# A change to a kernel

A Trainium2 kernel in raw Bass. Each change is traced through the code before it is run; then its result is given, and at the end why.

## The inputs

From the reference program:

~~~python
kernel_name = 'mk_adaln_d1_jaxref_r4_58890e'
_drawn_inputs = setup_inputs
def setup_inputs(seed: int=0):
    np.random.seed(seed)
    _w = jnp.asarray
    def _L0_attn_setup():
        import jax, jax.numpy as jnp
        import numpy as np
        B, T, EMB, HEADS = (4, 512, 256, 16)
        CHUNK = EMB // HEADS
        key = jax.random.key(seed)
        kx, kq, kk, kv, ku = jax.random.split(key, 5)
        s = CHUNK ** (-0.5)
        return {'x': jax.random.normal(kx, (B, T, EMB), jnp.float32), 'Wq': jax.random.normal(kq, (CHUNK, CHUNK), jnp.float32) * s, 'Wk': jax.random.normal(kk, (CHUNK, CHUNK), jnp.float32) * s, 'Wv': jax.random.normal(kv, (CHUNK, CHUNK), jnp.float32) * s, 'Wu': jax.random.normal(ku, (EMB, EMB), jnp.float32) * EMB ** (-0.5), 'bu': jnp.zeros((EMB,), jnp.float32)}
    _L0_attn_in = _L0_attn_setup()
    def _L0_ffn_setup():
        import jax, jax.numpy as jnp
        import numpy as np
        E = 16
        K = 4
        NG = 4
        TG = 2
        SCALE = 2.5
        NORM_TOPK = True
        H = 256
        I = 128
        SH_I = I * 2
        B, S = (2, 512)
        key = jax.random.key(seed)
        ks = jax.random.split(key, 9)
        def w(k, shape, fan_in):
            return jax.random.normal(k, shape, jnp.float32) * (1.0 / np.sqrt(fan_in))
        return {'hidden_states': jax.random.normal(ks[0], (B, S, H), jnp.float32), 'gate_w': w(ks[1], (E, H), H), 'gate_bias': jnp.zeros((E,), jnp.float32), 'Wg': w(ks[2], (E, I, H), H), 'Wu': w(ks[3], (E, I, H), H), 'Wd': w(ks[4], (E, H, I), I), 'Ws_g': w(ks[5], (SH_I, H), H), 'Ws_u': w(ks[6], (SH_I, H), H), 'Ws_d': w(ks[7], (H, SH_I), SH_I)}
    _L0_ffn_in = _L0_ffn_setup()
    _L0_c = _w((lambda *s: np.random.randn(*s).astype(np.float32) * 0.05)(1, 256))
    _L0_wmod = _w((lambda *s: np.random.randn(*s).astype(np.float32) * 0.05)(256, 6 * 256) * 256 ** (-0.5))
    _d = {'L0_attn_x': _L0_attn_in['x'], 'L0_attn_Wq': _L0_attn_in['Wq'], 'L0_attn_Wk': _L0_attn_in['Wk'], 'L0_attn_Wv': _L0_attn_in['Wv'], 'L0_attn_Wu': _L0_attn_in['Wu'], 'L0_attn_bu': _L0_attn_in['bu'], 'L0_ffn_gate_w': _L0_ffn_in['gate_w'], 'L0_ffn_gate_bias': _L0_ffn_in['gate_bias'], 'L0_ffn_Wg': _L0_ffn_in['Wg'], 'L0_ffn_Wu': _L0_ffn_in['Wu'], 'L0_ffn_Wd': _L0_ffn_in['Wd'], 'L0_ffn_Ws_g': _L0_ffn_in['Ws_g'], 'L0_ffn_Ws_u': _L0_ffn_in['Ws_u'], 'L0_ffn_Ws_d': _L0_ffn_in['Ws_d'], 'L0_c': _L0_c, 'L0_wmod': _L0_wmod}
    _x0 = _d['L0_attn_x']
    _d['L0_attn_x'] = jax.random.normal(jax.random.fold_in(jax.random.key(seed), 1), (1, 4096, 256), dtype=_x0.dtype)
    del _x0
    return _d
def setup_inputs(seed=0):
    import zlib
    import numpy as np
    out = dict(_drawn_inputs(seed))
    spreads = {'L0_attn_bu': (0.0, 0.1), 'L0_ffn_gate_bias': (0.0, 0.1)}
    factors = {}
    for name, (base, spread) in spreads.items():
        noise = np.random.default_rng([zlib.crc32(name.encode()), seed]).standard_normal(out[name].shape)
        drawn = base * np.exp(spread * noise) if base else spread * noise
        out[name] = jnp.asarray(drawn.astype(out[name].dtype))
    for name, factor in factors.items():
        out[name] = (out[name] * factor).astype(out[name].dtype)
    return out
~~~

## The kernel

This version passes the check below. Parts that the changes do not touch are left out, as marked.

~~~python
from contextlib import ExitStack
import concourse.bass as bass
from concourse import mybir
F32 = mybir.dt.float32
F32R = mybir.dt.float32r
BF16 = mybir.dt.bfloat16
ALU = mybir.AluOpType
ACT = mybir.ActivationFunctionType
AX_X = mybir.AxisListType.X
P = 128
T = 4096
D = 256
H = 16
C = D // H
NS = D // P
NT = T // P
BW = 512
NB = T // BW
TPB = BW // P
# ... lines 20 to 27 left out
E = 16
# ... lines 29 to 32 left out
I = 128
U = E + 2
WU = 2 * NS * I + D
# ... lines 36 to 40 left out
def prepare(nc, t, d):
    with ExitStack() as ctx:
        def sb(name, shape, dt):
            return ctx.enter_context(nc.sbuf_tensor(name, shape, dt))
        def sem(name):
            return ctx.enter_context(nc.semaphore(name))
        QKR = 4
        wmod = sb("wmod", [P, NS, 6 * D], F32)
# ... lines 49 to 53 left out
        hT = t["h2"]
        xn = sb("xn", [P, 2, TPB, D], F32)
        stats = sb("stats", [P, NT, 6], F32)
        mv = sb("mv", [P, NT, 2], F32)
        ve = sb("ve", [P, NT], F32)
        rstd = sb("rstd", [P, NT], F32)
        half = sb("half", [P, NT], F32)
        grow = sb("grow", [1, 2 * D], F32)
        gtmp = sb("gtmp", [1, 3, D], F32)
        burow = sb("burow", [1, D], F32)
# ... lines 64 to 67 left out
        tp = [ctx.enter_context(nc.psum_tensor(f"tp{i}", [P, BW], F32)) for i in range(2)]
        qk = [ctx.enter_context(nc.psum_tensor(f"qk{i}", [P, BW], F32)) for i in range(QKR)]
        modp = ctx.enter_context(nc.psum_tensor("modp", [P, BW], F32))
# ... lines 71 to 76 left out
        s_grow, s_bc, s_ve, s_rstd, s_xn = sem("ga_row"), sem("ga_bcast"), sem("ve"), sem("rstd"), sem("xn")
        s_tp, s_hT, s_wbd = sem("transposed"), sem("hT_ready"), sem("wbd_ready")
        s_qk, s_p1, s_r, s_p2, s_p3 = sem("qk_psum"), sem("part1"), sem("rest"), sem("part2"), sem("part3")
        GT = NT // 4
        chunks = [(b, s, w) for b in range(NB) for s in range(NS) for w in range(2)]
        with nc.Block() as block:
            @block.sync
            def _(sp):
# ... lines 85 to 91 left out
                for which in ("qs", "ks"):
                    for k in range(3):
                        sp.dma_start(d[which][k, D:HPAD * C, :], t["qst"][0][0:C, :]).then_inc(s_zero, 16)
# ... lines 95 to 102 left out
            def _(pool):
# ... lines 104 to 110 left out
                link(pool.memset(t["identf"][:, :], 0.0))
                link(pool.affine_select(out=t["identf"][:, :], in_=t["identf"][:, :], compare_op=ALU.not_equal,
# ... lines 113 to 125 left out
                link(pool.memset(t["v"][:, :, D:HPAD * C], 0.0))
# ... lines 127 to 147 left out
            def _(dve):
# ... lines 149 to 154 left out
                link(dve.tensor_copy(t["identb"][:, :], t["identf"][:, :]))
                link(dve.tensor_tensor(t["sel"][:, :], t["identf"][:, 0:32], t["identf"][:, 32:64], ALU.add))
                link(dve.tensor_tensor(t["sel"][:, :], t["sel"][:, :], t["identf"][:, 64:96], ALU.add))
                link(dve.tensor_tensor(t["sel"][:, :], t["sel"][:, :], t["identf"][:, 96:128], ALU.add))
                dve.wait_ge(s_wr, 16 * 3 * P // C)
                scale = float(D) ** -0.25
# ... lines 161 to 172 left out
                def gates():
                    floor_gate(t["mod"][:, 10:12], gbt)
                    link(dve.tensor_copy(t["gb"][:, :], gbt[:, 0, :]))
                    link(dve.tensor_copy(gtmp[:, 0, :], modp[0:1, 16:16 + D]))
                    floor_gate(gtmp[:, 0, :], gtmp)
                    link(dve.tensor_copy(grow[:, 0:D], gtmp[:, 0, :]))
                    dve.wait_ge(s_bu, 16)
                    dve.tensor_tensor(grow[:, D:2 * D], gtmp[:, 0, :], burow[:, :], ALU.mult).then_inc(s_mod, 1)
# ... lines 181 to 187 left out
                def statistics(g):
# ... lines 189 to 193 left out
                    for i in ts:
                        ins = dve.bn_aggr(mv[:, i, :], stats[:, i, :])
                    link(ins)
                    dve.tensor_scalar(ve[:, ts[0]:ts[-1] + 1], mv[:, ts[0]:ts[-1] + 1, 1], EPS, None,
                                      ALU.add).then_inc(s_ve, 1)
                def normalised(b):
                    dve.wait_ge(s_rstd, b // 2 + 1)
                    if b >= 2:
                        dve.wait_ge(s_tp, NS * (b - 1))
                    for i in range(TPB * b, TPB * (b + 1)):
                        dve.tensor_scalar(xn[:, b % 2, i % TPB, :], t["x"][:, i, :], mv[:, i, 0:1], rstd[:, i:i + 1],
                                          ALU.subtract, ALU.mult).then_inc(s_xn, 1)
# ... lines 206 to 214 left out
                normalised(0)
                statistics(1)
                normalised(1)
                gates()
                for b in range(NB):
                    if b % 2 == 0 and b // 2 + 2 < 4:
                        statistics(b // 2 + 2)
                    if b + 2 < NB:
                        normalised(b + 2)
# ... lines 224 to 227 left out
            def _(act):
# ... lines 229 to 235 left out
                def modulated(b):
                    for s in range(NS):
                        act.wait_ge(s_tp, NS * b + s + 1)
                        act.activation(hT[:, b, s, :], tp[s][:, :], ACT.Identity,
                                       scale=t["mod"][:, 2 + s:3 + s], bias=t["mod"][:, s:s + 1]).then_inc(s_hT, 1)
                def part2(c):
                    i = c % QKR
                    act.wait_ge(s_r, c + 1)
                    act.activation(parts[:, i, 1, :], rest[:, i, :], ACT.Copy).then_inc(s_p2, 1)
                modulated(0)
                for c, (b, s, w) in enumerate(chunks):
                    i = c % QKR
                    if c % 4 == 0 and b + 1 < NB:
                        modulated(b + 1)
# ... lines 250 to 252 left out
                    act.activation(parts[:, i, 0, :], qk[i][:, :], ACT.Copy).then_inc(s_p1, 1)
# ... lines 254 to 257 left out
            def _(pe):
# ... lines 259 to 264 left out
                for s in range(NS):
                    ins = pe.matmul(modp[0:1, 16:16 + D], scol[:, s:s + 1], wmod[:, s, 2 * D:3 * D],
# ... lines 267 to 270 left out
                def turn(b):
                    pe.wait_ge(s_xn, TPB * (b + 1))
                    for s in range(NS):
                        if b:
                            pe.wait_ge(s_hT, NS * (b - 1) + s + 1)
                        for i in range(TPB):
                            ins = pe.transpose(tp[s][:, i * P:(i + 1) * P],
                                               xn[:, b % 2, i, s * P:(s + 1) * P], t["identf"][:, :])
                        ins.then_inc(s_tp, 1)
                turn(0)
                for c, (b, s, w) in enumerate(chunks):
                    if c % 4 == 0:
                        if b + 1 < NB:
                            turn(b + 1)
# ... lines 285 to 292 left out
UNITS = [(slot, j, k) for slot in (0, 1) for j in range(NB) for k in range(TPB * (j + 1))]
# ... lines 294 to 302 left out
def schedule():
    ahead = [job for j in range(LEAD) for job in tile_jobs(0, j)]
    pair = [job for slot, j in [(0, j) for j in range(LEAD, NB)] + [(1, j) for j in range(NB)] +
# ... lines 306 to 319 left out
    for i, job in enumerate(ahead):
        maxima(job, -MT_LAG)
        if i % 3 == 2 and i // 3 < NT // 2:
            events.append(("VP", i // 3))
    assert len(ahead) // 3 >= NT // 2
# ... lines 325 to 328 left out
    for s in range(NU + WRAP):
# ... lines 330 to 341 left out
        if k == TPB * NB - 1:
# ... lines 343 to 366 left out
    def wait(self, name, mark=None):
# ... lines 368 to 380 left out
def attend(nc, t, d):
    with ExitStack() as ctx:
        def sb(name, shape, dt):
            return ctx.enter_context(nc.sbuf_tensor(name, shape, dt))
        NP = 8
        prob = sb("prob", [P, NP, BW], F32)
        mx = sb("mx", [P, M_SLOTS, TPB, NB // SW], F32)
# ... lines 388 to 393 left out
        S = [ctx.enter_context(nc.psum_tensor(f"S{i}", [P, SW * BW], F32)) for i in range(S_SLOTS)]
        ST = [ctx.enter_context(nc.psum_tensor(f"ST{i}", [P, BW], F32)) for i in range(ST_SLOTS)]
        O = ctx.enter_context(nc.psum_tensor("O", [P, BW], F32))
        M = ctx.enter_context(nc.psum_tensor("M", [P, BW], F32))
# ... lines 398 to 400 left out
        q = {n: ctx.enter_context(nc.semaphore("at_" + n)) for n in names}
        s_vp, s_vc = ctx.enter_context(nc.semaphore("vp_full")), ctx.enter_context(nc.semaphore("v_copied"))
        qst, kst, vpad = t["qst"], t["kst"], t["vpad"]
        prologue, turn = schedule()
        def run(eng, section, over=()):
# ... lines 406 to 413 left out
            with eng.Fori(0, H // 2) as pair:
                part(turn, pair * 2)
# ... lines 416 to 424 left out
        with nc.Block() as block:
# ... lines 426 to 437 left out
            def _(pe):
                read = []
                mrow = {}
                def section(events, led, _):
# ... lines 442 to 444 left out
                    for kind, e in events:
# ... lines 446 to 464 left out
                        elif kind == "VP":
                            if e >= ST_SLOTS:
                                pe.wait_ge(s_vc, e - ST_SLOTS + 1)
                            for i in range(2):
                                n = 2 * e + i
                                for s in range(NS):
                                    ins = pe.matmul(ST[e % ST_SLOTS][:, i * D + s * P:i * D + (s + 1) * P],
                                                    t["h2"][:, n // TPB, s, n % TPB * P:(n % TPB + 1) * P],
# ... lines 473 to 485 left out
                        elif kind == "ST":
# ... lines 487 to 489 left out
                            if s == 0:
                                pe.wait_ge(s_vc, NT // 2)
# ... lines 492 to 535 left out
            def _(act):
                def vcopy(slot, head):
                    act.activation(vpad[slot][:, :, 0:C], t["v"][:, :, bass.ds(head * C, C)],
                                   ACT.Copy).then_inc(q["v_full"], 1)
                def section(events, led, h):
                    for kind, e in events:
                        if kind == "VP":
                            act.wait_ge(s_vp, e + 1)
                            act.activation(t["v"][:, 2 * e:2 * e + 2, 0:D],
                                           ST[e % ST_SLOTS][:, :].rearrange("p (a n) -> p a n", a=2),
                                           ACT.Copy).then_inc(s_vc, 1)
                        elif kind == "MT":
# ... lines 548 to 550 left out
                            act.activation(qst[slot][ROWS:SROWS, j * BW:(j + 1) * BW], M[ROWS:SROWS, :],
                                           ACT.Copy).then_inc(q["m_copied"], 1)
# ... lines 553 to 563 left out
                        elif kind == "OD":
# ... lines 565 to 567 left out
                            act.activation(od[0:rows, j % 2, :], O[0:rows, :], ACT.Copy).then_inc(q["od_done"], 1)
                        elif kind == "V":
                            if events is prologue:
                                act.wait_ge(s_vc, NT // 2)
# ... lines 572 to 574 left out
                        elif kind == "FREE":
                            act.activation(tok[:, 0:1], t["mod"][0:1, 0:1], ACT.Copy).then_inc(q["heads_free"], 1)
# ... lines 577 to 593 left out
                            dve.tensor_reduce(mq[:, j % M_SLOTS, :], mx[:, j % M_SLOTS, :, 0:c + 1], AX_X,
                                              ALU.max).then_inc(q["m_full"], 1)
                        elif kind == "YO":
                            slot, j = e
                            led.raised("y_full")
                            led.wait("y_full")
                            y = M[:, 0:32 * TPB].rearrange("p (a c) -> p a c", c=32)
                            dve.reciprocal(rl[:, j % 2, :], y[:, :, C]).then_inc(q["y_chain"], 1)
                            led.raised("y_chain")
                            led.wait("y_chain")
                            dve.tensor_tensor(
                                t["y"][:, TPB * j:TPB * j + TPB, bass.ds((h + slot) * C, C)], y[:, :, 0:C],
                                rl[:, j % 2, :].unsqueeze(2).broadcast_to([P, TPB, C]),
                                ALU.mult).then_inc(q["y_done"], 1)
                run(dve, section)
            @block.gpsimd
            def _(pool):
                def section(events, led, h):
                    for kind, e in events:
                        if kind == "X":
                            x = t["x"][:, bass.ds(h * 2 + e, 1), :].rearrange("p a n -> p (a n)")
                            pool.tensor_tensor(x, x, t["gab"][:, D:2 * D], ALU.add)
                        elif kind == "S" and e[2]:
                            j = e[1][1] % M_SLOTS
                            led.raised("m_full")
                            led.wait("m_full")
                            pool.tensor_scalar(nm[:, j, :], mq[:, j, :], -1.0, None,
                                               ALU.mult).then_inc(q["s_last_read"], 1)
                            pool.tensor_scalar(mt[:, j, :, 0], mq[:, j, :], -1.0, None,
                                               ALU.mult).then_inc(q["pool_chain"], 1)
                            led.raised("pool_chain")
                            led.wait("pool_chain")
                            pool.tensor_tensor(mt[:, j, :, 1], nm[:, j, :], mt[:, j, :, 0],
                                               ALU.subtract).then_inc(q["mt_full"], 1)
                run(pool, section)
def project(nc, t, d):
    with ExitStack() as ctx:
        def sb(name, shape, dt):
            return ctx.enter_context(nc.sbuf_tensor(name, shape, dt))
        def sem(name):
            return ctx.enter_context(nc.semaphore(name))
        WR = 3
        QT = 2 * TPB
        cuts = [[u for u in range(U) if u * NB // U == b] for b in range(NB)]
        wraw = sb("wraw", [P, WR, WU], F32)
        wu = sb("wu", [P, NS, D], F32)
# ... lines 640 to 646 stand in the diff
        rstd = sb("rstd2", [P, 2, TPB], F32)
        half = sb("half2", [P, TPB], F32)
        sc = sb("sc", [P, NT, E], F32)
        sfc = sb("sfc", [P, QT, E], F32)
        left = sb("left", [P, QT, E], F32)
        gs = sb("gs", [P, QT, NG], F32)
        grank = sb("grank", [P, QT, NG], F32)
        gtmp = sb("gtmp2", [P, QT, NG], F32)
        top = sb("top", [P, QT, 8], F32)
        wsum = sb("wsum", [P, QT], F32)
        cwe = sb("cwe", [P, 4, P], F32)
        cwT = sb("cwT", [P, 4, P], F32)
        tpy = [ctx.enter_context(nc.psum_tensor(f"tpy{i}", [P, BW], F32)) for i in range(2)]
        pj = [ctx.enter_context(nc.psum_tensor(f"pj{i}", [P, BW], F32)) for i in range(2)]
        tpx = [ctx.enter_context(nc.psum_tensor(f"tpx{i}", [P, BW], F32)) for i in range(2)]
        gl = ctx.enter_context(nc.psum_tensor("gl", [P, NT * E], F32))
        tpc = ctx.enter_context(nc.psum_tensor("tpc", [P, 4 * P], F32))
        s_w = [sem(f"wraw_in{i}") for i in range(WR)]
        s_wu, s_gw, s_bias, s_x1, s_cwo = sem("wu_in"), sem("gw_in"), sem("bias_in"), sem("x1_out"), sem("cw_out")
        s_hi, s_dve, s_cut, s_half = sem("high_parts"), sem("dve_chain2"), sem("cut"), sem("half_ready")
        s_tpy, s_yT, s_wus, s_pj, s_x1r = sem("tpy"), sem("yT_ready"), sem("wu_scaled"), sem("pj"), sem("x1_ready")
# ... lines 668 to 673 stand in the diff
                for u in range(U):
                    if u >= WR:
                        sp.wait_ge(s_cut, u - WR + 1)
                    sp.dma_start(wraw[:, u % WR, :], d["wcat"][u]).then_inc(s_w[u % WR], 16)
            @block.scalar
            def _(act):
                act.dma_start(wu[:, :, :], d["WuT"].rearrange("(s p) n -> p s n", p=P)).then_inc(s_wu, 16)
                act.dma_start(gwT[:, :, :], d["gwT"].rearrange("(s p) n -> p s n", p=P)).then_inc(s_gw, 16)
                act.dma_start(bias[:, :], d["gbias"].unsqueeze(0).broadcast_to([P, E])).then_inc(s_bias, 16)
                def turned(b):
                    if b >= 1:
                        act.wait_ge(s_pj, 2 * b)
                    for s in range(NS):
                        act.wait_ge(s_tpy, NS * b + s + 1)
                        act.activation(yT[:, s, :], tpy[s][:, :], ACT.Copy).then_inc(s_yT, 1)
                def sigmoid(g):
                    act.wait_ge(s_gl, g + 1)
                    act.activation(sc[:, g * QT:(g + 1) * QT, :],
                                   gl[:, g * P:(g + 1) * P].rearrange("p (a n) -> p a n", n=E),
                                   ACT.Sigmoid).then_inc(s_sig, 1)
                def weights(g):
                    act.wait_ge(s_tpc, g + 1)
                    act.activation(cwT[:, g, :], tpc[:, g * P:(g + 1) * P], ACT.Copy).then_inc(s_cwT, 1)
# ... lines 697 to 709 stand in the diff
                                       scale=t["mod"][:, 8 + s:9 + s],
                                       bias=t["mod"][:, 6 + s:7 + s]).then_inc(s_h2, 1)
# ... lines 712 to 723 stand in the diff
            def _(pool):
                pool.memset(half[:, :], -0.5).then_inc(s_half, 1)
                pool.wait_ge(s_half, 1)
                for b in range(NB):
                    pool.wait_ge(s_ve, b + 1)
                    pool.tensor_tensor(rstd[:, b % 2, :], ve[:, b % 2, :], half[:, :], ALU.pow).then_inc(s_rstd, 1)
                    for u in cuts[b]:
                        pool.wait_ge(s_hi, u + 1)
                        pool.tensor_tensor(wlo[:, u, :], wraw[:, u % WR, :], whi[:, u, :],
                                           ALU.subtract).then_inc(s_cut, 1)
            @block.vector
            def _(dve):
                n = [0]
                def link(ins):
                    n[0] += 1
                    ins.then_inc(s_dve, 1)
                    dve.wait_ge(s_dve, n[0])
                dve.wait_ge(s_wu, 16)
                for s in range(NS):
                    dve.tensor_tensor(wu[:, s, :], wu[:, s, :], t["gab"][:, 0:D], ALU.mult).then_inc(s_wus, 1)
                def residual(b):
                    for i in range(2):
                        dve.wait_ge(s_pj, 2 * b + i + 1)
                        x = t["x"][:, TPB * b + 2 * i:TPB * b + 2 * i + 2, :]
                        dve.tensor_tensor(x, x, pj[i][:, :].rearrange("p (a n) -> p a n", a=2),
                                          ALU.add).then_inc(s_x1r, 1)
                    dve.wait_ge(s_x1r, 2 * b + 2)
                    for i in range(TPB):
                        ins = dve.bn_stats(stats[:, b % 2, i, :], t["x"][:, TPB * b + i, :])
                    link(ins)
                    for i in range(TPB):
                        ins = dve.bn_aggr(mv[:, b % 2, i, :], stats[:, b % 2, i, :])
                    link(ins)
# ... lines 757 to 765 stand in the diff
                    dve.wait_ge(s_sig, g + 1)
                    dve.wait_ge(s_bias, 16)
                    link(dve.tensor_tensor(sfc[:, :, :], score, bias[:, :].unsqueeze(1).broadcast_to([P, QT, E]),
                                           ALU.add))
                    g4 = sfc[:, :, :].rearrange("p t (g k) -> p t g k", k=E // NG)
                    pairs = [(a, b) for a in range(4) for b in range(a + 1, 4)]
                    for m, (a, b) in enumerate(pairs):
                        dst = gtmp if m else gs
                        link(dve.tensor_tensor(dst[:, :, :], g4[:, :, :, a], g4[:, :, :, b], ALU.add))
                        if m:
                            link(dve.tensor_tensor(gs[:, :, :], gs[:, :, :], gtmp[:, :, :], ALU.max))
                    for i in range(NG):
                        ins = dve.memset(grank[:, :, i:i + 1], float(NG - 1 - i))
                    link(ins)
                    for k in range(1, NG):
                        n = NG - k
                        link(dve.tensor_tensor(gtmp[:, :, 0:n], gs[:, :, 0:n], gs[:, :, k:NG], ALU.is_ge))
                        link(dve.tensor_tensor(grank[:, :, k:NG], grank[:, :, k:NG], gtmp[:, :, 0:n], ALU.add))
                        link(dve.tensor_tensor(grank[:, :, 0:n], grank[:, :, 0:n], gtmp[:, :, 0:n], ALU.subtract))
                    link(dve.tensor_scalar(gtmp[:, :, :], grank[:, :, :], float(TG) - 0.5, None, ALU.is_lt))
                    keep = gtmp[:, :, :].unsqueeze(3).broadcast_to([P, QT, NG, E // NG])
                    link(dve.tensor_tensor(g4, g4, keep, ALU.mult))
                    link(dve.tensor_scalar(gtmp[:, :, :], gtmp[:, :, :], -1.0, -MASKED, ALU.add, ALU.mult))
                    link(dve.tensor_tensor(g4, g4, keep, ALU.add))
                    for i in range(QT):
                        ins = dve.max(top[:, i, :], sfc[:, i, :])
                    link(ins)
                    link(dve.memset(top[:, :, TOPK:8], MASKED))
                    for i in range(QT):
                        ins = dve.match_replace(left[:, i, :], top[:, i, :], sfc[:, i, :], MASKED)
                    link(ins)
                    link(dve.tensor_tensor(left[:, :, :], sfc[:, :, :], left[:, :, :], ALU.is_gt))
                    link(dve.tensor_tensor(score, score, left[:, :, :], ALU.mult))
                    link(dve.tensor_reduce(wsum[:, :], score, AX_X, ALU.add))
                    link(dve.tensor_scalar(wsum[:, :], wsum[:, :], 1e-20, None, ALU.add))
                    link(dve.reciprocal(wsum[:, :], wsum[:, :]))
# ... lines 802 to 815 stand in the diff
                    for s in range(NS):
                        if b >= 1:
                            pe.wait_ge(s_yT, NS * (b - 1) + s + 1)
                        for i in range(TPB):
                            ins = pe.transpose(tpy[s][:, i * P:(i + 1) * P],
                                               t["y"][:, TPB * b + i, s * P:(s + 1) * P], t["identf"][:, :])
                        ins.then_inc(s_tpy, 1)
                def proj(b):
                    pe.wait_ge(s_yT, NS * (b + 1))
                    for i in range(TPB):
                        if b >= 1 and i % 2 == 0:
                            pe.wait_ge(s_x1r, 2 * (b - 1) + i // 2 + 1)
                        for s in range(NS):
                            ins = pe.matmul(pj[i // 2][:, (i % 2) * D:(i % 2 + 1) * D],
                                            yT[:, s, i * P:(i + 1) * P], wu[:, s, :],
                                            start=(s == 0), stop=(s == NS - 1))
                        if i % 2:
                            ins.then_inc(s_pj, 1)
                def normed(b):
                    pe.wait_ge(s_xn, TPB * (b + 1))
                    for s in range(NS):
# ... lines 837 to 843 stand in the diff
                    pe.wait_ge(s_h2, NS * (b + 1))
                    for i in range(TPB * b, TPB * b + TPB):
                        for s in range(NS):
                            ins = pe.matmul(gl[:, i * E:(i + 1) * E], t["h2"][:, b, s, (i - TPB * b) * P:(i - TPB * b + 1) * P], gwT[:, s, :],
                                            start=(s == 0), stop=(s == NS - 1))
                    if b % 2:
                        ins.then_inc(s_gl, 1)
# ... lines 851 to 873 stand in the diff
            return ctx.enter_context(nc.sbuf_tensor(name, shape, dt))
        whi, wlo, h2 = t["whi"], t["wlo"], t["h2"]
        HC = E // 4
        hhi = sb("hhi", [P, 2, NS, BW], F32R)
        hlo = sb("hlo", [P, 2, NS, BW], F32R)
        cwb = sb("cwb", [P, 2 * HC, BW], F32)
        sg = sb("sg", [P, 2, BW], F32)
        pr = sb("pr", [P, 2, BW], F32)
        ahi = sb("ahi", [P, 2, BW], F32R)
        alo = sb("alo", [P, 2, BW], F32R)
        x1 = sb("x1b", [P, 2, TPB * D], F32)
        tok = sb("tok4", [1, 2], F32)
        hg = [ctx.enter_context(nc.psum_tensor(f"hg{i}", [P, BW], F32)) for i in range(2)]
        hu = [ctx.enter_context(nc.psum_tensor(f"hu{i}", [P, BW], F32)) for i in range(2)]
        ya = [ctx.enter_context(nc.psum_tensor(f"ya{i}", [P, NS, BW], F32)) for i in range(2)]
        names = ("h_full", "h_free", "gu_full", "silu", "dve_chain", "pr_full", "ahi_done", "act_full", "y_full",
                 "z_add", "z_full", "zt_full", "out_full", "cw_free", "x1_in0", "x1_in1", "cw_in0", "cw_in1",
                 "out_done0", "out_done1")
        q = {n: ctx.enter_context(nc.semaphore("ex_" + n)) for n in names}
        z = sb("z", [P, NS, BW], F32)
        def settle(eng, counts):
            for n, c in counts:
                eng.wait_ge(q[n], c)
            eng.drain()
            for n, c in counts:
                eng.nop().then_inc(q[n], -c)
        seq = [(p, u) for p in range(2) for u in range(U)]
        NQ = len(seq)
        with nc.Block() as block:
            @block.sync
            def _(sp):
                sp.sem_inc(q["cw_free"], 2)
                with sp.Fori(0, NB // 2) as pair:
                    b = pair * 2
                    for p in range(2):
                        sp.dma_start(x1[:, p, :], d["x1"][bass.ds(b + p, 1), :, :].rearrange("a p n -> (a p) n")
                                     ).then_inc(q[f"x1_in{p}"], 16)
                        for k in range(4):
                            sp.wait_ge(q["cw_free"], 4 * p + k + 1)
                            src = d["cw"][bass.ds(pair, 1), k * HC:(k + 1) * HC, p * BW:(p + 1) * BW]
                            sp.dma_start(cwb[:, k % 2 * HC:(k % 2 + 1) * HC, :], src.broadcast_to([P, HC, BW])
                                         ).then_inc(q[f"cw_in{k % 2}"], 16)
                    for p in range(2):
                        sp.wait_ge(q["out_full"], p + 1)
                        dst = d["out"][bass.ds((b + p) * TPB, TPB), :, :].rearrange("a p n -> p a n")
                        sp.dma_start(dst, x1[:, p, :].rearrange("p (a n) -> p a n", a=TPB)
# ... lines 920 to 926 left out
            def _(pool):
                pool.sem_inc(q["h_free"], 2)
                with pool.Fori(0, NB // 2) as pair:
                    b = pair * 2
                    for p in range(2):
                        pool.wait_ge(q["h_free"], p + 1)
                        src = h2[:, bass.ds(b + p, 1), :, :].rearrange("p a s n -> p (a s) n")
# ... lines 934 to 939 left out
            def _(pe):
                def up(n):
# ... lines 942 to 944 left out
                    for k, bank in ((0, hg[n % 2]), (1, hu[n % 2])):
                        m = 0
                        for s in range(NS):
                            c0 = (k * NS + s) * I
                            for w, h in ((whi, hhi), (whi, hlo), (wlo, hhi)):
# ... lines 950 to 953 left out
                def down(n):
                    p, u = seq[n]
                    pe.wait_ge(q["act_full"], n + 1)
                    for s in range(NS):
                        c0 = 2 * NS * I + s * P
                        for m, (w, a) in enumerate(((whi, ahi), (whi, alo), (wlo, ahi))):
# ... lines 960 to 963 left out
                def back(p):
                    pe.wait_ge(q["z_full"], 2 * p + 2)
                    out = ya[p][:, :, :].rearrange("p s (i n) -> p (s i) n", n=D)
                    for i in range(TPB):
                        for s in range(NS):
                            ins = pe.transpose(out[:, i, s * P:(s + 1) * P], z[:, s, i * P:(i + 1) * P],
                                               t["identf"][:, :])
                    ins.then_inc(q["zt_full"], 1)
                with pe.Fori(0, NB // 2):
# ... lines 973 to 982 left out
            def _(act):
                def scaled(p):
                    for s in range(NS):
                        act.wait_ge(q["z_add"], 2 * p + s + 1)
                        act.activation(z[:, s, :], z[:, s, :], ACT.Copy, scale=t["gb"][:, s:s + 1]
                                       ).then_inc(q["z_full"], 1)
                def token(name):
                    act.activation(tok[:, 0:1], t["mod"][0:1, 0:1], ACT.Copy).then_inc(q[name], 1)
                def high(n):
                    act.wait_ge(q["pr_full"], n + 1)
                    act.activation(ahi[:, n % 2, :], pr[:, n % 2, :], ACT.Copy).then_inc(q["ahi_done"], 1)
                    if seq[n][1] < E and seq[n][1] % HC == HC - 1:
                        token("cw_free")
                with act.Fori(0, NB // 2):
                    for n in range(NQ):
# ... lines 998 to 1001 left out
                        high(n)
# ... lines 1003 to 1007 left out
            def _(dve):
                with dve.Fori(0, NB // 2) as pair:
                    b = pair * 2
                    chain = [0]
                    def summed(p):
                        dve.wait_ge(q["y_full"], p + 1)
                        for s in range(NS):
                            dve.tensor_tensor(z[:, s, :], ya[p][:, s, :],
                                              h2[:, bass.ds(b + p, 1), s, :].rearrange("p a n -> p (a n)"), ALU.add).then_inc(q["z_add"], 1)
# ... lines 1017 to 1021 left out
                    for n in range(NQ):
                        p, u = seq[n]
                        dve.wait_ge(q["silu"], n + 1)
                        if u < E:
# ... lines 1026 to 1047 left out
def build(nc, d):
    with ExitStack() as ctx:
        def sb(c, name, shape, dt):
            return c.enter_context(nc.sbuf_tensor(name, shape, dt))
        t = {}
        t["identf"] = sb(ctx, "identf", [P, P], F32)
        t["mod"] = sb(ctx, "mod", [P, 12], F32)
        t["gb"] = sb(ctx, "gb", [P, NS], F32)
        t["h2"] = sb(ctx, "h2", [P, NB, NS, BW], F32)
        t["y"] = t["h2"][:, :, :, :].rearrange("p b s n -> p (b s n)").rearrange("p (i n) -> p i n", n=D)
        with ExitStack() as mid:
            t["gab"] = sb(mid, "gab", [P, 2 * D], F32)
            t["x"] = sb(mid, "xres", [P, NT, D], F32)
            with ExitStack() as early:
# ... lines 1062 to 1066 left out
                t["v"] = sb(early, "v", [P, NT, HPAD * C], F32)
                t["vpad"] = [sb(early, f"vpad{i}", [P, NT, 32], F32) for i in range(2)]
# ... lines 1069 to 1072 left out
            for name in ("whi", "wlo"):
                t[name] = ctx.enter_context(nc.sbuf_tensor(name, [P, U, WU], F32R, side="right"))
            project(nc, t, d)
        experts(nc, t, d)
_OUT = ((1, T, D), "float32")
def kernel(**inputs):
# ... lines 1079 to 1082 left out
    def units(w, s):
        both = _np.concatenate([w, s.reshape(2, I, D)], axis=0)
        return both.transpose(0, 2, 1).reshape(U, NS, P, I).transpose(0, 2, 1, 3).reshape(U, P, NS * I)
    down = _np.concatenate([a["L0_ffn_Wd"].transpose(0, 2, 1), a["L0_ffn_Ws_d"].T.reshape(2, I, D)], axis=0)
    arrays = {
        "x": a["L0_attn_x"], "c": a["L0_c"], "wmod": a["L0_wmod"], "bu": a["L0_attn_bu"],
        "WqT": a["L0_attn_Wq"].T, "WkT": a["L0_attn_Wk"].T, "WvT": a["L0_attn_Wv"].T,
        "WuT": a["L0_attn_Wu"].T, "gwT": a["L0_ffn_gate_w"].T, "gbias": a["L0_ffn_gate_bias"],
# ... lines 1091 to 1099 left out
    d["x1"] = nc.dram_tensor("x1", [NB, P, TPB * D], F32).ap()
    d["cw"] = nc.dram_tensor("cw", [NB // 2, E, 2 * BW], F32).ap()
# ... lines 1102 to 1106 left out
~~~

## The check

Each version is built for the chip and then run in the instruction-level simulator with its race detector on. The run must end, and the outputs must be finite and agree with the reference within bounds. A version can fail by a data race, a semaphore race, a deadlock, NaN or inf, wrong values, a read of memory that it has not written, or a refusal by the build. The simulator fills memory that was never written with NaN and refuses most reads of bytes that still belong to an earlier tile.

## Change 1, to the kernel above

~~~diff
--- before.py
+++ after.py
@@ -640,7 +640,7 @@
         gwT = sb("gwT", [P, NS, E], F32)
         bias = sb("bias", [P, E], F32)
         yT = sb("yT", [P, NS, BW], F32)
-        xn = sb("xn2", [P, TPB, D], F32)
+        xn = sb("xn2", [P, 2, TPB, D], F32)
         stats = sb("stats2", [P, 2, TPB, 6], F32)
         mv = sb("mv2", [P, 2, TPB, 2], F32)
         ve = sb("ve2", [P, 2, TPB], F32)
@@ -668,6 +668,7 @@
         s_ve, s_rstd, s_xn, s_tpx, s_h2 = sem("ve_ready"), sem("rstd_ready"), sem("xn_ready"), sem("tpx"), sem("h2_ready")
         s_gl, s_sig, s_cw, s_tpc, s_cwT = sem("gl"), sem("sigmoid"), sem("cw_ready"), sem("tpc"), sem("cwT_ready")
         whi, wlo = t["whi"], t["wlo"]
+        STEPS = NB + 5
         with nc.Block() as block:
             @block.sync
             def _(sp):
@@ -697,13 +698,10 @@
                     act.wait_ge(s_cwT, g + 1)
                     dst = d["cw"][g].rearrange("e (a k) -> (e a) k", k=P)
                     act.dma_start(dst, cwT[:, g, :]).then_inc(s_cwo, 16)
-                turned(0)
-                for b in range(NB):
-                    if b + 1 < NB:
-                        turned(b + 1)
-                    for u in cuts[b]:
-                        act.wait_ge(s_w[u % WR], 16 * (u // WR + 1))
-                        act.activation(whi[:, u, :], wraw[:, u % WR, :], ACT.Copy).then_inc(s_hi, 1)
+                def high(u):
+                    act.wait_ge(s_w[u % WR], 16 * (u // WR + 1))
+                    act.activation(whi[:, u, :], wraw[:, u % WR, :], ACT.Copy).then_inc(s_hi, 1)
+                def modulated(b):
                     for s in range(NS):
                         act.wait_ge(s_tpx, NS * b + s + 1)
                         act.activation(t["h2"][:, b, s, :], tpx[s][:, :], ACT.Identity,
@@ -712,12 +710,18 @@
                     act.wait_ge(s_x1r, 2 * (b + 1))
                     act.dma_start(d["x1"][b], t["x"][:, TPB * b:TPB * b + TPB, :].rearrange(
                         "p a n -> p (a n)")).then_inc(s_x1, 16)
-                    if b >= 2 and b % 2 == 0:
-                        sigmoid(b // 2 - 1)
-                    if b >= 3 and b % 2:
-                        weights((b - 3) // 2)
-                sigmoid(3)
-                weights(3)
+                for k in range(STEPS):
+                    if k < NB:
+                        turned(k)
+                    if 0 < k <= NB:
+                        for u in cuts[k - 1]:
+                            high(u)
+                    if 0 <= k - 3 < NB:
+                        modulated(k - 3)
+                    if k >= 5 and k % 2:
+                        sigmoid((k - 5) // 2)
+                    if k >= 6 and k % 2 == 0:
+                        weights((k - 6) // 2)
                 act.wait_ge(s_x1, 16 * NB)
                 act.wait_ge(s_cwo, 64)
             @block.gpsimd
@@ -757,9 +761,10 @@
                     dve.tensor_scalar(ve[:, b % 2, :], mv[:, b % 2, :, 1], EPS, None, ALU.add).then_inc(s_ve, 1)
                 def normalised(b):
                     dve.wait_ge(s_rstd, b + 1)
-                    dve.wait_ge(s_tpx, NS * b)
+                    if b >= 2:
+                        dve.wait_ge(s_tpx, NS * (b - 1))
                     for i in range(TPB):
-                        dve.tensor_scalar(xn[:, i, :], t["x"][:, TPB * b + i, :], mv[:, b % 2, i, 0:1],
+                        dve.tensor_scalar(xn[:, b % 2, i, :], t["x"][:, TPB * b + i, :], mv[:, b % 2, i, 0:1],
                                           rstd[:, b % 2, i:i + 1], ALU.subtract, ALU.mult).then_inc(s_xn, 1)
                 def router(g):
                     score = sc[:, g * QT:(g + 1) * QT, :]
@@ -802,14 +807,13 @@
                     link(dve.tensor_scalar(wsum[:, :], wsum[:, :], RSCALE, None, ALU.mult))
                     dve.tensor_tensor(cwe[:, g, :].rearrange("p (e a) -> p a e", e=E), score,
                                       wsum[:, :].unsqueeze(2).broadcast_to([P, QT, E]), ALU.mult).then_inc(s_cw, 1)
-                residual(0)
-                for b in range(NB):
-                    if b + 1 < NB:
-                        residual(b + 1)
-                    normalised(b)
-                    if b >= 2 and b % 2 == 0:
-                        router(b // 2 - 1)
-                router(3)
+                for k in range(STEPS):
+                    if 0 <= k - 1 < NB:
+                        residual(k - 1)
+                    if 0 <= k - 2 < NB:
+                        normalised(k - 2)
+                    if k >= 5 and k % 2:
+                        router((k - 5) // 2)
             @block.tensor
             def _(pe):
                 def turn(b):
@@ -837,7 +841,7 @@
                         if b >= 1:
                             pe.wait_ge(s_h2, NS * (b - 1) + s + 1)
                         for i in range(TPB):
-                            ins = pe.transpose(tpx[s][:, i * P:(i + 1) * P], xn[:, i, s * P:(s + 1) * P],
+                            ins = pe.transpose(tpx[s][:, i * P:(i + 1) * P], xn[:, b % 2, i, s * P:(s + 1) * P],
                                                t["identf"][:, :])
                         ins.then_inc(s_tpx, 1)
                 def logits(b):
@@ -851,23 +855,20 @@
                 def weights(g):
                     pe.wait_ge(s_cw, g + 1)
                     pe.transpose(tpc[:, g * P:(g + 1) * P], cwe[:, g, :], t["identf"][:, :]).then_inc(s_tpc, 1)
-                turn(0)
-                pe.wait_ge(s_wus, NS)
-                turn(1)
-                proj(0)
-                pe.wait_ge(s_gw, 16)
-                for b in range(NB):
-                    if b + 2 < NB:
-                        turn(b + 2)
-                    if b + 1 < NB:
-                        proj(b + 1)
-                    normed(b)
-                    if b >= 1:
-                        logits(b - 1)
-                    if b >= 3 and b % 2:
-                        weights((b - 3) // 2)
-                logits(NB - 1)
-                weights(3)
+                for k in range(STEPS):
+                    if k < NB:
+                        turn(k)
+                    if k == 1:
+                        pe.wait_ge(s_wus, NS)
+                        pe.wait_ge(s_gw, 16)
+                    if 0 <= k - 1 < NB:
+                        proj(k - 1)
+                    if 0 <= k - 3 < NB:
+                        normed(k - 3)
+                    if 0 <= k - 4 < NB:
+                        logits(k - 4)
+                    if k >= 6 and k % 2 == 0:
+                        weights((k - 6) // 2)
 def experts(nc, t, d):
     with ExitStack() as ctx:
         def sb(name, shape, dt):
~~~

### Trace

**Step 1. Hunks in order.**
- `xn` becomes `[P, 2, TPB, D]`, 4 KiB more per partition.
- `STEPS = NB + 5` = 13, so k runs 0..12.
- Scalar queue: `turned`, `high`, `modulated`, `sigmoid`, `weights` are placed by k. They touch yT, whi, tpx, h2, gl, sc, tpc, cwT.
- Vector: `normalised` writes `xn[:, b % 2]` and waits `s_tpx >= NS*(b-1)` from b = 2. `residual`, `normalised` and `router` are placed by k.
- Tensor: `normed` reads `xn[:, b % 2]`. `turn`, `proj`, `normed`, `logits`, `weights` are placed by k. The waits on `s_wus` and `s_gw` move to k == 1.

**Step 2. Space.** Is there room for 4096 more bytes? WU = 2·2·128+256 = 768 words = 3072 B.
- whi and wlo: 2·18·3072 = 110592.
- h2 32768, identf 512, mod and gb 56, gab 2048, x 32768. Running total 178744.
- wraw 9216, wu 2048, gwT 128, bias 64, yT 4096, xn 8192. Total 202488.
- stats to half 336, sc to wsum 3744, cwe and cwT 4096. Total 210664.

The Trainium skill's SBUF page gives about 208 KiB usable, 212992 B. About 2.3 KB remains, and padding of the tiny tensors takes little of it. It fits.

**Step 3. Coverage of the loops.** With NB = 8:
- turn and turned: k 0..7. proj and residual: k 1..8. high over cuts[0..7]: k 1..8.
- normalised: k 2..9. normed and modulated: k 3..10. logits: k 4..11.
- sigmoid and router: k 5, 7, 9, 11, g 0..3. weights: k 6, 8, 10, 12, g 0..3.

Every block and group appears once on each engine. `s_x1` reaches 128 and `s_cwo` reaches 64.

**Step 4. xn reuse.** Can `normalised(2)` overwrite slot 0 while the array still reads it? It waits `s_tpx >= 2`, both halves of `normed(0)`. `normalised(7)` waits 12, that is normed(0..5), and slot 1 was last read by `normed(5)`. The reader's use is covered by `pe.wait_ge(s_xn, TPB * (b + 1))`. Closed by `dve.wait_ge(s_tpx, NS * (b - 1))`.

**Step 5. mv, ve and rstd, two slots.** `residual(b)` runs at k = b+1, after `normalised(b-2)` at k = b. That call had waited `s_rstd >= b-1`, so Pool has read `ve[b%2]`. Pool's `pow` of b waits `s_ve >= b+1`, raised after the linked statistics that follow `normalised(b-2)` on the FIFO vector queue. These slots hold.

**Step 6. Deadlock.** At k:
- `turned(k)` needs `s_pj >= 2k`, from `proj(k-1)` at tensor step k. That needs `turned(k-1)` and `residual(k-2)`, both at step k-1.
- `modulated(k-3)` needs `normed(k-3)` at step k, which needs `normalised(k-3)` at vector step k-1.
- `router(g)` at 2g+5 needs `sigmoid(g)` at 2g+5, then `logits(2g+1)` at tensor 2g+5, then `modulated(2g+1)` at 2g+4.
- `weights(g)` on the tensor queue at 2g+6 needs that router.

Weight ring: cuts are {0,1,2},{3,4},{5,6},{7,8},{9,10,11},{12,13},{14,15},{16,17}. Unit 11, at scalar step 5, needs `s_cut >= 9`, unit 8 in Pool's block 3, gated by `residual(3)` at vector step 4. Unit 3 needs unit 0. No cycle appears.

**Step 7. y under h2.** `t["y"]` block b is the same 1024 words as `h2` block b. `modulated(b)` at step b+3 follows `turned(b)`, which waited on `s_tpy` for `turn(b)`. The old y block is consumed first.

**Step 8. tpy, tpx, pj, yT.** Writers wait on `s_yT`, `s_h2`, `s_x1r` and `s_pj` respectively, counted per block, all unchanged. `wu` is guarded before proj(0) at k = 1, and gwT before logits(0) at k = 4.

**Step 9. The bank gl.** It is `[P, 512]` F32 = 2 KiB, one bank for all blocks. The scalar engine reads columns 128g..128g+127 in `sigmoid(g)`; the tensor engine writes `logits(b)` to columns 64b..64b+63. Is `logits(2g+2)` ordered after `sigmoid(g)`? Take g = 0.

Scalar step 5: `turned(5)`, high, `modulated(2)`, then `sigmoid(0)` on `s_gl >= 1`.

Tensor step 5 ends with `logits(1)`, which raises s_gl. Step 6 is then:
- `turn(6)` waits s_yT up to 12: turned(5), ahead of sigmoid(0).
- `proj(5)` waits s_yT 12 and s_x1r up to 10: residual(4), first in vector step 5.
- `normed(3)` waits s_xn 16: normalised(3), vector step 5, which stands before `router(0)`. It also waits s_h2 up to 6: modulated(2).
- `logits(2)` waits s_h2 6: modulated(2), ahead of sigmoid(0).
- Only afterwards does `weights(0)` wait on `s_cw`.

No wait up to `logits(2)` depends on `s_sig`, on router(0), or on any scalar instruction after sigmoid(0).

**Step 10. Did the removed order supply this?** Formerly `normalised(3)` came after `router(0)`, which waits `s_sig >= 1`. `normed(3)` waited on its xn before `logits(2)`, so sigmoid(0) had completed. The new vector loop puts `normalised(k - 2)` ahead of the router in the same step, and xn(3) is released earlier. The removed chain was the only edge.

**Step 11. Last such case.** g = 2: scalar step 9 is `modulated(6)` then `sigmoid(2)`. Tensor step 10 has no turn and no proj. After modulated(6)'s second half only four transposes stand before `logits(6)`, while the scalar engine issues a DMA and starts the sigmoid. Real overlap in time is plausible. g = 3 has no later logits.

**Step 12. Does disjointness of columns help?** sigmoid(0) reads 0..127 and logits(2) writes 128..191, so no bytes are shared. The Trainium skill's PSUM page says that a TensorE write and a ScalarE read on one bank and quadrant at once raise a collision even at disjoint columns, and asks for guarding by bank. Both cover all four quadrants.

**Step 13. tpc.** Tensor `weights(g+1)` waits `s_cw >= g+2`, needing sigmoid(g+1), issued on the scalar FIFO after `weights(g)`. This bank stays ordered.

**Step 14. Weighing.** Space, ring slots, counts and progress close. The one open pair is `sigmoid(g)` reading gl against `logits(2g+2)` writing the same bank, for g = 0, 1, 2, with no ordering wait. The values would be right if nothing collided, so the expected first failure is a PSUM bank conflict reported as a data race. The doubt is whether the detector flags a same-bank pair with disjoint columns whenever it is unordered, or only when it overlaps in time.

Verdict before the run: it fails with a data race (chance of passing: 27 in 100).

### Result

The version failed with a data race.

~~~text
PsumBankConflict: PSUM bank conflict (core 0): PE WRITE(gl) and the earlier Activation READ(gl) both use PSUM bank 6, partitions 0-31, and nothing orders them: the earlier instruction is Activation instruction #2770 and engine PE is only synchronized with Activation instructions through #2768.
Prior Instruction I-5179 : ACT Activation wait:S[gl]>=1 out=[dt.float32@sc_set:[[512, 128], [1, 128]]] in=[dt.float32@gl_set:[[512, 128], [1, 128]], 0, 1, 0] func=ActivationFunctionType.Sigmoid  update:S[sigmoid]++1
Current Instruction I-6048 :  PE Matmult wait:S[h2_ready]>=6 out=[dt.float32@gl_set+128:[[512, 128], [1, 16]]] in=[dt.float32@gwT_set:[[32, 128], [1, 16]], dt.float32@h2_set+2048:[[8192, 128], [1, 128]]] start_tensor_calc=True stop_tensor_calc=False tile_size=(128, 128) tile_position=(0, 0) 
~~~

## Trying a fix

Step 9 found it: Activation #2770 is `sigmoid(0)` reading `gl`, and the PE write at `gl_set+128` is `logits(2)`, ordered only by `h2_ready>=6`, through #2768. `logits(2g+2)` needs `s_sig >= g + 1`; waiting there keeps the new vector order.

~~~diff
--- before.py
+++ after.py
@@ -846,4 +846,6 @@
                         ins.then_inc(s_tpx, 1)
                 def logits(b):
+                    if b >= 2 and b % 2 == 0:
+                        pe.wait_ge(s_sig, b // 2)
                     pe.wait_ge(s_h2, NS * (b + 1))
                     for i in range(TPB * b, TPB * b + TPB):
~~~

`logits(2)`, `logits(4)` and `logits(6)` now wait for 1, 2 and 3 sigmoids, so each bank read ends before the next group's writes; the odd blocks follow in queue order. Sigmoid g needs only tensor work through step 2g+5, while its waiter stands at step 2g+6, so no cycle forms. No space is added. The remaining risk is another unordered pair that this message hid; the `tpc`, `xn` and statistics slots recount as ordered. Chance of passing: 92 in 100.

The patched version passed the check.

The run confirms that the wait on `s_sig` orders each `gl` read before the next even block's writes, and that no second fault stood behind it; the patched version was not run on a chip. It cures the fault with no more order than the bank needs, giving up the overlap of `sigmoid(g)` with `logits(2g + 2)`. The router could instead stand before `normalised(k - 2)`, undoing part of the new order.

## Why change 1 failed

The deciding rule is stated by the message and the Trainium skill's PSUM page: two engines on one bank and quadrant must be ordered, even at disjoint columns.

Before the change two chains protected these lines. `normalised(3)` followed `router(0)`, and `turn(5)` waited for `turned(4)`, issued after `sigmoid(0)`. The new loops turn both orders round.

On a chip. By that page it raises an error and can return wrong reads if the accesses overlap in time (not run).

The trace in hindsight. The forecast was right. Step 9 decided it, walking every wait of tensor step 6 up to `logits(2)` and finding none behind `sigmoid(0)`. Step 10 has a false claim: "The removed chain was the only edge". For g = 0 a second edge stood in the old code: `turn(5)` waited `s_yT` up to 10, from `turned(4)`, behind `sigmoid(0)`. The same holds for g = 1 through `turn(7)` and `turned(6)`; only g = 2 relied on the router chain alone. Step 14's doubt is settled in part: the checker reports an unordered pair at disjoint columns of one bank. Step 11's overlap in time on a chip remains not run.

To carry over. When work is moved to other steps of a software pipeline, recheck each PSUM bank that two engines access in the same quadrant, disjoint columns included: find the wait that orders the other engine's read before the next write, since it may have been supplied only by unrelated instructions' queue order.
